# A conditional second pass over all edge chunks for neighbours outside a chunk's 40-row run, entered on a flag computed on the chip, in a GNN edge-aggregation kernel

A Trainium2 kernel in raw Bass, reviewed for correctness before it was run.

## The reference

~~~python
import numpy as np
import jax
import jax.numpy as jnp
def _softmax(x, axis=-1):
    return jax.nn.softmax(x, axis=axis)
def _gelu(x):
    return jax.nn.gelu(x, approximate=True)
def _silu(x):
    return jax.nn.silu(x)
def _sigmoid(x):
    return jax.nn.sigmoid(x)
def _layernorm(x, axis=-1, eps=1e-05):
    m = jnp.mean(x, axis=axis, keepdims=True)
    v = jnp.var(x, axis=axis, keepdims=True)
    return (x - m) / jnp.sqrt(v + eps)
def _scatter_add(tgt, idx, src, axis=0):
    return tgt.at[idx].add(src)
def _segment_sum(src, seg, n):
    return jax.ops.segment_sum(src, seg, n)
kernel_name = 'mk_gnn_preln_d1_gnn_r8_87a6ae'
def setup_inputs(seed: int=0):
    np.random.seed(seed)
    _w = jnp.asarray
    def _rec_inputs():
        import jax
        import jax.numpy as jnp
        _gk = jax.random.key(seed)
        x = -0.0005121 + 1.001 * jax.random.normal(jax.random.fold_in(_gk, 1), (6250, 64), jnp.float32)
        src = jax.random.randint(jax.random.fold_in(_gk, 2), (200000,), 0, 6250, jnp.int32)
        dst = jax.random.randint(jax.random.fold_in(_gk, 3), (200000,), 0, 6250, jnp.int32)
        _o = jnp.argsort(dst, stable=True)
        src = src[_o]
        dst = dst[_o]
        edge_attr_64 = -7.08334e-05 + 0.999895 * jax.random.normal(jax.random.fold_in(_gk, 11), (200000, 64), jnp.float32)
        return (x, src, dst, edge_attr_64)
    x, src, dst, edge_attr_64 = _rec_inputs()
    def _L0_gnn_setup():
        import jax, jax.numpy as jnp
        import numpy as np
        N_BONDS = 6250
        N_EDGES = 75000
        BOND_DIM = 64
        SPH_DIM = 64
        UNITS = 64
        key = jax.random.key(seed)
        k1, k2, k3, k4, k5 = jax.random.split(key, 5)
        bond_features = jax.random.normal(k1, (N_BONDS, BOND_DIM), dtype=jnp.float32)
        edges_sph_features = jax.random.normal(k2, (N_EDGES, SPH_DIM), dtype=jnp.float32)
        seg = jnp.sort(jax.random.randint(k3, (N_EDGES,), 0, N_BONDS, dtype=jnp.int32))
        nbr = jax.random.randint(k4, (N_EDGES,), 0, N_BONDS, dtype=jnp.int32)
        edges_neighbor = jnp.stack([seg, nbr], axis=1)
        kernel = jax.random.normal(k5, (BOND_DIM + SPH_DIM, UNITS), dtype=jnp.float32) * 0.05
        bias = jnp.zeros((UNITS,), dtype=jnp.float32)
        return {'bond_features': bond_features, 'edges_sph_features': edges_sph_features, 'edges_neighbor': edges_neighbor, 'kernel': kernel, 'bias': bias}
    _L0_gnn_all = _L0_gnn_setup()
    _L0_gnn_in = {k: v for k, v in _L0_gnn_all.items() if k in ('kernel', 'bias')}
    del _L0_gnn_all
    return {'x': x, 'src': src, 'dst': dst, 'edge_attr_64': edge_attr_64, 'L0_gnn_kernel': _L0_gnn_in['kernel'], 'L0_gnn_bias': _L0_gnn_in['bias']}
def reference(x, src, dst, edge_attr_64, L0_gnn_kernel, L0_gnn_bias):
    import jax
    import jax.numpy as jnp
    def _L0_gnn_ref(bond_features, edges_sph_features, edges_neighbor, kernel, bias):
        import jax, jax.numpy as jnp
        import numpy as np
        N_BONDS = 6250
        N_EDGES = 75000
        BOND_DIM = 64
        SPH_DIM = 64
        UNITS = 64
        gathered = bond_features[edges_neighbor[:, 1]]
        concated = jnp.concatenate([gathered, edges_sph_features], axis=-1)
        aggregated = jax.ops.segment_sum(concated, edges_neighbor[:, 0], num_segments=N_BONDS, indices_are_sorted=True)
        return aggregated @ kernel + bias
    edge_index_t = jnp.stack([src, dst], axis=1)
    h = jnp.maximum(_layernorm(x, axis=-1), 0.0)
    x = x + _L0_gnn_ref(h, edge_attr_64, edge_index_t, L0_gnn_kernel, L0_gnn_bias)
    return x
_drawn_inputs = setup_inputs
def setup_inputs(seed=0):
    import zlib
    import numpy as np
    out = dict(_drawn_inputs(seed))
    spreads = {'L0_gnn_bias': (0.0, 0.426)}
    factors = {}
    for name, (base, spread) in spreads.items():
        noise = np.random.default_rng([zlib.crc32(name.encode()), seed]).standard_normal(out[name].shape)
        drawn = base * np.exp(spread * noise) if base else spread * noise
        out[name] = jnp.asarray(drawn.astype(out[name].dtype))
    for name, factor in factors.items():
        out[name] = (out[name] * factor).astype(out[name].dtype)
    return out
~~~

## The kernel before

This version passed the check below.

~~~python
import concourse.bass as bass
from concourse import mybir
from contextlib import ExitStack
N_NODES, N_EDGES, F, P = 6250, 200000, 64, 128
HI = -(-N_NODES // P)
LAST = N_NODES - (HI - 1) * P
CHUNK_J = 8
CHUNK = CHUNK_J * P
CHUNKS = N_EDGES // CHUNK
REST_P = (N_EDGES - CHUNKS * CHUNK) // CHUNK_J
SPAN = 40
Z_COLS = F + SPAN
HALF_J = CHUNK_J // 2
TURNS = (CHUNKS + 1) // 2
SRC, REL, AWAY, DST = range(4)
ACC_ROWS = N_NODES + P
def gnn_kernel(nc, x, src, dst, attr, kern, bias, out):
    fp32, i32 = mybir.dt.float32, mybir.dt.int32
    ALU, ACT, AX = mybir.AluOpType, mybir.ActivationFunctionType, mybir.AxisListType
    assert CHUNKS % 2 == 1 and REST_P * CHUNK_J == N_EDGES - CHUNKS * CHUNK
    ctx = ExitStack()
    with ctx:
        def sb(name, shape, dt):
            return ctx.enter_context(nc.sbuf_tensor(name, shape, dt))
        def pb(name, shape, dt):
            return ctx.enter_context(nc.psum_tensor(name, shape, dt))
        def sem(name):
            return ctx.enter_context(nc.semaphore(name))
        xres = sb("xres", [P, HI, F], fp32)
        tab = sb("tab", [P, CHUNKS + 1, 4, CHUNK_J], fp32)
        base_row = sb("base_row", [1, CHUNKS + 1], i32)
        ident = sb("ident", [P, P], fp32)
        before = sb("before", [P, P], fp32)
        iota_span = sb("iota_span", [P, SPAN], fp32)
        spare_row = sb("spare_row", [P, 1], fp32)
        ones = sb("ones", [P, 1], fp32)
        w_h = sb("w_h", [F, F], fp32)
        bias_b = sb("bias_b", [P, F], fp32)
        cover = sb("cover", [P, 3], fp32)
        bad = sb("bad", [1, 1], i32)
        z = [sb(f"z{b}", [P, CHUNK_J, Z_COLS], fp32) for b in range(2)]
        w_rows = [sb(f"w_rows{b}", [Z_COLS, F], fp32) for b in range(2)]
        cur = [sb(f"cur{b}", [P, 4, CHUNK_J], fp32) for b in range(2)]
        same = sb("same", [P, CHUNK_J, P], fp32)
        earlier = sb("earlier", [P, CHUNK_J, P], fp32)
        dup = sb("dup", [P, CHUNK_J], fp32)
        zt = sb("zt", [Z_COLS, CHUNK_J, P], fp32)
        y = [sb(f"y{b}", [P, CHUNK_J, F], fp32) for b in range(2)]
        to_row = [sb(f"to_row{b}", [P, CHUNK_J], i32) for b in range(2)]
        acc_in = sb("acc_in", [P, CHUNK_J, HI, F], fp32)
        zeros = acc_in[:, 0, :, :]
        ln = acc_in[:, 1, :, :]
        ln_sq = acc_in[:, 2, :, :]
        hw = acc_in[:, 3, :, :]
        ht = acc_in[0:F, 4:6, :, :].rearrange("p a b c -> p (a b c)")[:, 0:HI * P]
        chunk_rows = acc_in[:, 6:8, :, :].rearrange("p a b c -> p (a b c)")
        dst_chunk = chunk_rows[:, 0:2 * CHUNK].bitcast(i32).rearrange("p (g e) -> p g e", e=CHUNK)
        src_chunk = chunk_rows[:, 2 * CHUNK:4 * CHUNK].bitcast(i32).rearrange("p (g e) -> p g e", e=CHUNK)
        chunk_f = sb("chunk_f", [P, 2, 2, CHUNK], fp32)
        base_f = sb("base_f", [P, 2], fp32)
        ln_m = sb("ln_m", [P, HI], fp32)
        ln_var = sb("ln_var", [P, HI], fp32)
        ln_rstd = sb("ln_rstd", [P, HI], fp32)
        ps_t = pb("ps_t", [P, 2, HALF_J, P], fp32)
        ps_z = pb("ps_z", [P, 2, HALF_J, P], fp32)
        ps_y = pb("ps_y", [P, 2, CHUNK_J, F], fp32)
        ps_p = pb("ps_p", [P, 2, 512], fp32)
        acc = [nc.dram_tensor(f"acc{j}", [ACC_ROWS, F], fp32, kind="Internal").ap() for j in range(CHUNK_J)]
        hw_dram = nc.dram_tensor("hw_dram", [N_NODES, F], fp32, kind="Internal").ap()
        base_b = sb("base_b", [P, CHUNKS + 1], fp32)
        in_run = chunk_f[:, :, :, :].rearrange("p a b c -> p (a b c)")[:, 0:(CHUNKS + 1) * CHUNK_J].rearrange(
            "p (c j) -> p c j", j=CHUNK_J)
        def turned_bank(i):
            t = (ps_t, ps_z)[i % 2]
            return t[:, :, :, :].rearrange("p a b c -> p (a b) c")
        def ps_y_bank(i):
            return ps_y[:, i, :, :].rearrange("p j f -> p (j f)")
        chunk_in = sem("chunk_in")
        hw_part = sem("hw_part")
        base_turned = sem("base_turned")
        step1, step2, step3 = sem("earlier_ready"), sem("dup_ready"), sem("move_ready")
        rest_clear = sem("rest_clear")
        base_in = sem("base_in")
        base_ready = sem("base_ready")
        x_clear = sem("x_clear")
        x_in = sem("x_in")
        w_in = sem("w_in")
        bias_in = sem("bias_in")
        zero_ready = sem("zero_ready")
        zeroed = [sem(f"zeroed{j}") for j in range(CHUNK_J)]
        consts = sem("consts")
        dve = sem("dve")
        ln_centred = sem("ln_centred")
        ln_squared = sem("ln_squared")
        ln_var_ready = sem("ln_var_ready")
        ln_std = sem("ln_std")
        h_ready = sem("h_ready")
        ht_ready = sem("ht_ready")
        ht_kept = sem("ht_kept")
        hw_ready = sem("hw_ready")
        hw_stored = sem("hw_stored")
        rows_ready = sem("rows_ready")
        turned = sem("turned")
        turned_kept = sem("turned_kept")
        covered = sem("covered")
        total = sem("total")
        bad_ready = sem("bad_ready")
        z_landed = [sem(f"z_landed{b}") for b in range(2)]
        w_landed = [sem(f"w_landed{b}") for b in range(2)]
        cur_ready = sem("cur_ready")
        span_ready = sem("span_ready")
        t_ready = sem("t_ready")
        m_ready = sem("m_ready")
        z_ready = sem("z_ready")
        z_kept = sem("z_kept")
        y_ready = sem("y_ready")
        y_kept = sem("y_kept")
        row_ready = sem("row_ready")
        added = [sem(f"added{j}") for j in range(CHUNK_J)]
        acc_landed = [sem(f"acc_landed{j}") for j in range(CHUNK_J)]
        out_ready = sem("out_ready")
        stored = sem("stored")
        full = CHUNKS * CHUNK
        dst_c = dst[0:full].rearrange("(c e) -> c e", e=CHUNK)
        src_c = src[0:full].rearrange("(c e) -> c e", e=CHUNK)
        attr_c = attr[0:full, :].rearrange("(c p j) f -> c p j f", p=P, j=CHUNK_J)
        attr_rest = attr[full:N_EDGES, :].rearrange("(p j) f -> p j f", j=CHUNK_J)
        def blocks_of(t):
            return t[0:(HI - 1) * P, :].rearrange("(b p) f -> p b f", p=P), t[(HI - 1) * P:N_NODES, :]
        def until(eng, semaphore, value):
            if not isinstance(value, int) or value > 0:
                eng.wait_ge(semaphore, value)
        def chunks(eng, body):
            body(0, 0, P)
            body(0, 1, P)
            with eng.Fori(1, TURNS - 1) as turn:
                body(turn, 0, P)
                body(turn, 1, P)
            body(TURNS - 1, 0, P)
            body(TURNS - 1, 1, REST_P)
        groups = ((0, P), (1, CHUNKS + 1 - P))
        block = ctx.enter_context(nc.Block())
        @block.sync
        def _(sp):
            sp.wait_ge(rest_clear, 2)
            for rows, arr, arr_c in ((src_chunk, src, src_c), (dst_chunk, dst, dst_c)):
                sp.dma_start(rows[:, 0, :], arr_c[0:P, :]).then_inc(chunk_in, 16)
                sp.dma_start(rows[0:CHUNKS - P, 1, :], arr_c[P:CHUNKS, :]).then_inc(chunk_in, 16)
                sp.dma_start(rows[CHUNKS - P:CHUNKS - P + 1, 1, 0:N_EDGES - full],
                             arr[full:N_EDGES].rearrange("(a e) -> a e", a=1)).then_inc(chunk_in, 16)
            with nc.allow_non_contiguous_dma(reason="one word per chunk"):
                sp.dma_start(base_row[0:1, 0:CHUNKS], dst_c[:, 0:1].rearrange("c a -> a c")).then_inc(base_in, 16)
            sp.dma_start(base_row[0:1, CHUNKS:CHUNKS + 1],
                         dst[full:full + 1].rearrange("(a e) -> a e", a=1)).then_inc(base_in, 16)
            for b in range(2):
                sp.dma_start(w_rows[b][0:F, :], kern[F:2 * F, :]).then_inc(w_in, 16)
            def load_attr(turn, b, n):
                c = turn * 2 + b
                until(sp, z_ready, 2 * (c - 1))
                piece = attr_rest if n == REST_P else attr_c[c, :, :, :]
                sp.dma_start(z[b][0:n, :, 0:F], piece).then_inc(z_landed[b], 16)
            def load_run(turn, b, n):
                c = turn * 2 + b
                base = sp.value_load(base_row[0:1, bass.ds(c, 1)], min_val=0, max_val=N_NODES - SPAN)
                until(sp, y_ready, c - 1)
                sp.dma_start(w_rows[b][F:Z_COLS, :], hw_dram[bass.ds(base, SPAN), :]).then_inc(w_landed[b], 16)
            def load(turn, b, n):
                load_attr(turn, b, n)
                load_run(turn, b, n)
            load_attr(0, 0, P)
            load_attr(0, 1, P)
            for j in range(CHUNK_J):
                if j == 0:
                    sp.wait_ge(zero_ready, 1)
                most = acc[j][0:HI * P, :].rearrange("(p b) f -> p b f", p=P)
                sp.dma_start(most, zeros).then_inc(zeroed[j], 16)
                sp.dma_start(acc[j][HI * P:ACC_ROWS, :], zeros[0:ACC_ROWS - HI * P, 0, :]).then_inc(zeroed[j], 16)
                if j == 0:
                    sp.wait_ge(hw_part, -(-HI // CHUNK_J))
                    most, last = blocks_of(hw_dram)
                    sp.dma_start(most, hw[:, 0:HI - 1, :]).then_inc(hw_stored, 16)
                    sp.dma_start(last, hw[0:LAST, HI - 1, :]).then_inc(hw_stored, 16)
            sp.wait_ge(base_ready, 1)
            sp.wait_ge(hw_stored, 32)
            load_run(0, 0, P)
            load_run(0, 1, P)
            with sp.Fori(1, TURNS - 1) as turn:
                load(turn, 0, P)
                load(turn, 1, P)
            load(TURNS - 1, 0, P)
            load(TURNS - 1, 1, REST_P)
            for j in range(CHUNK_J):
                sp.wait_ge(added[j], 16 * (CHUNKS + 1))
                most, last = blocks_of(acc[j])
                sp.dma_start(acc_in[:, j, 0:HI - 1, :], most).then_inc(acc_landed[j], 16)
                sp.dma_start(acc_in[0:LAST, j, HI - 1, :], last).then_inc(acc_landed[j], 16)
            most, last = blocks_of(out)
            sp.wait_ge(out_ready, 1)
            sp.dma_start(most, xres[:, 0:HI - 1, :]).then_inc(stored, 16)
            sp.dma_start(last, xres[0:LAST, HI - 1, :]).then_inc(stored, 16)
            sp.wait_ge(stored, 32)
        @block.gpsimd
        def _(pool):
            pos = dict(allow_small_or_imprecise_dtypes=True)
            nc.gpsimd.memset(src_chunk[:, 1, :], -1).then_inc(rest_clear, 1)
            nc.gpsimd.memset(dst_chunk[:, 1, :], -1).then_inc(rest_clear, 1)
            nc.gpsimd.memset(zeros, 0.0).then_inc(zero_ready, 1)
            nc.gpsimd.memset(ones[:, :], 1.0)
            nc.gpsimd.memset(before[:, :], 1.0)
            nc.gpsimd.memset(ident[:, :], 0.0).then_inc(consts, 1)
            pool.wait_ge(consts, 1)
            nc.gpsimd.affine_select(out=ident[:, :], in_=ident[:, :], pattern=[[-1, P]], base=0,
                                    channel_multiplier=1, compare_op=ALU.not_equal, fill=1.0)
            nc.gpsimd.affine_select(out=before[:, :], in_=before[:, :], pattern=[[-1, P]], base=0,
                                    channel_multiplier=1, compare_op=ALU.is_gt, fill=0.0)
            nc.gpsimd.iota(iota_span[:, :], pattern=[[1, SPAN]], base=0, channel_multiplier=0, **pos)
            nc.gpsimd.iota(spare_row[:, :], pattern=[[1, 1]], base=N_NODES, channel_multiplier=1,
                           **pos).then_inc(consts, 1)
            def add(turn, b, n):
                c = turn * 2 + b
                pool.wait_ge(row_ready, c + 1)
                pool.wait_ge(y_kept, c + 1)
                for j in range(CHUNK_J):
                    if isinstance(c, int) and c == 0:
                        pool.wait_ge(zeroed[j], 32)
                    until(pool, added[j], 16 * c)
                    pool.nop(nofuse=True)
                    nc.gpsimd.indirect_dma_start(
                        out=acc[j][:, :], out_offset=bass.IndirectOffsetOnAxis(ap=to_row[b][0:n, j:j + 1], axis=0),
                        in_=y[b][0:n, j, :], in_offset=None, compute_op=ALU.add).then_inc(added[j], 16)
            chunks(pool, add)
        @block.scalar
        def _(act):
            act.wait_ge(x_clear, 1)
            most, last = blocks_of(x)
            act.dma_start(xres[:, 0:HI - 1, :], most).then_inc(x_in, 16)
            act.dma_start(xres[0:LAST, HI - 1, :], last).then_inc(x_in, 16)
            act.dma_start(w_h[:, :], kern[0:F, :]).then_inc(w_in, 16)
            act.dma_start(bias_b[:, :], bias.rearrange("(a f) -> a f", a=1).broadcast_to([P, F])).then_inc(bias_in, 16)
            act.wait_ge(ln_centred, 1)
            nc.scalar.square(ln_sq, ln).then_inc(ln_squared, 1)
            act.wait_ge(ln_var_ready, 1)
            nc.scalar.sqrt(ln_rstd[:, :], ln_var[:, :]).then_inc(ln_std, 1)
            for i, b in enumerate(range(0, HI, HALF_J)):
                n = min(HALF_J, HI - b)
                act.wait_ge(ht_ready, i + 1)
                nc.scalar.copy(ht[:, b * P:(b + n) * P], ps_p[0:F, i % 2, 0:n * P]).then_inc(ht_kept, 1)
            for i, b in enumerate(range(0, HI, CHUNK_J)):
                n = min(CHUNK_J, HI - b)
                act.wait_ge(hw_ready, i + 1)
                last = nc.scalar.copy(hw[:, b:b + n, :].rearrange("p b f -> p (b f)"), ps_y_bank(i % 2)[:, 0:n * F])
                last.then_inc(hw_part, 1)
            def keep(turn, b, n):
                c = turn * 2 + b
                for h in range(2):
                    act.wait_ge(z_ready, 2 * c + h + 1)
                    if h == 0:
                        until(act, y_ready, c)
                    nc.scalar.copy(zt[:, h * HALF_J:(h + 1) * HALF_J, 0:n],
                                   ps_z[0:Z_COLS, h, :, 0:n]).then_inc(z_kept, 1)
                act.wait_ge(y_ready, c + 1)
                for j in range(CHUNK_J):
                    until(act, added[j], 16 * (c - 1))
                nc.scalar.copy(y[b][0:n, :, :], ps_y[0:n, b, :, :]).then_inc(y_kept, 1)
            chunks(act, keep)
        @block.vector
        def _(vec):
            links = [0]
            def link(ins):
                links[0] += 1
                ins.then_inc(dve, 1)
                vec.wait_ge(dve, links[0])
            nc.vector.memset(xres[:, HI - 1, :], 0.0).then_inc(x_clear, 1)
            nc.vector.memset(cover[:, :], 0.0)
            vec.wait_ge(x_in, 32)
            link(nc.vector.tensor_reduce(ln_m[:, :], xres[:, :, :], AX.X, ALU.add))
            link(nc.vector.tensor_scalar(ln_m[:, :], ln_m[:, :], 1.0 / F, None, ALU.mult))
            nc.vector.tensor_tensor(ln, xres[:, :, :], ln_m[:, :].unsqueeze(2).broadcast_to([P, HI, F]),
                                    ALU.subtract).then_inc(ln_centred, 1)
            vec.wait_ge(ln_squared, 1)
            link(nc.vector.tensor_reduce(ln_var[:, :], ln_sq, AX.X, ALU.add))
            nc.vector.tensor_scalar(ln_var[:, :], ln_var[:, :], 1.0 / F, 1e-5, ALU.mult,
                                    ALU.add).then_inc(ln_var_ready, 1)
            vec.wait_ge(ln_std, 1)
            link(nc.vector.reciprocal(ln_rstd[:, :], ln_rstd[:, :]))
            link(nc.vector.tensor_tensor(ln, ln, ln_rstd[:, :].unsqueeze(2).broadcast_to([P, HI, F]), ALU.mult))
            nc.vector.tensor_scalar(ln, ln, 0.0, None, ALU.max).then_inc(h_ready, 1)
            vec.wait_ge(base_in, 32)
            nc.vector.tensor_scalar(base_row[:, :], base_row[:, :], float(N_NODES - SPAN), None,
                                    ALU.min).then_inc(base_ready, 1)
            vec.wait_ge(chunk_in, 96)
            link(nc.vector.tensor_scalar(base_f[:, :], dst_chunk[:, :, 0], float(N_NODES - SPAN), None, ALU.min))
            for g, n in groups:
                nc.vector.tensor_copy(chunk_f[:, 0, g, :], src_chunk[:, g, :])
                nc.vector.tensor_copy(chunk_f[:, 1, g, :], dst_chunk[:, g, :]).then_inc(rows_ready, 1)
            vec.wait_ge(consts, 2)
            for q, section in enumerate((SRC, DST)):
                for g, n in groups:
                    i = 2 * q + g
                    vec.wait_ge(turned, i + 1)
                    nc.vector.tensor_copy(tab[:, g * P:g * P + n, section, :].rearrange("p c j -> p j c"),
                                          turned_bank(i)[:, :, 0:n]).then_inc(turned_kept, 1)
            vec.wait_ge(base_turned, 1)
            vec.wait_ge(turned_kept, 4)
            link(nc.vector.tensor_copy(base_b[:, :], ps_p[:, 0, 0:CHUNKS + 1]))
            link(nc.vector.tensor_tensor(tab[:, :, REL, :], tab[:, :, DST, :],
                                         base_b[:, :].unsqueeze(2).broadcast_to([P, CHUNKS + 1, CHUNK_J]),
                                         ALU.subtract))
            link(nc.vector.tensor_scalar(tab[:, :, AWAY, :], tab[:, :, SRC, :], -1.0, spare_row[:, 0:1], ALU.mult,
                                         ALU.add))
            link(nc.vector.tensor_scalar(in_run, tab[:, :, REL, :], 0.0, SPAN - 1.0, ALU.max, ALU.min))
            link(nc.vector.tensor_tensor(in_run, in_run, tab[:, :, REL, :], ALU.is_equal))
            link(nc.vector.tensor_reduce(cover[:, 0:1], in_run[:, 0:CHUNKS, :], AX.XY, ALU.add))
            link(nc.vector.tensor_reduce(cover[0:REST_P, 1:2], in_run[0:REST_P, CHUNKS, :], AX.X, ALU.add))
            nc.vector.tensor_reduce(cover[:, 2:3], cover[:, 0:2], AX.X, ALU.add).then_inc(covered, 1)
            vec.wait_ge(total, 1)
            nc.vector.tensor_scalar(bad[0:1, 0:1], ps_p[0:1, 1, 0:1], N_EDGES - 0.5, None, ALU.is_lt).then_inc(bad_ready, 1)
            def fetch(c, b):
                nc.vector.tensor_copy(cur[b][:, :, :].rearrange("p s j -> p (s j)"),
                                      tab[:, bass.ds(c, 1), :, :].rearrange("p c s j -> p (c s j)")
                                      ).then_inc(cur_ready, 1)
            def compare(turn, b, n):
                c = turn * 2 + b
                until(vec, y_ready, c - 1)
                fetch(c, b)
                vec.wait_ge(cur_ready, c + 1)
                until(vec, z_ready, 2 * (c - 1))
                nc.vector.tensor_tensor(
                    z[b][:, :, F:Z_COLS],
                    iota_span[:, :].unsqueeze(1).broadcast_to([P, CHUNK_J, SPAN]),
                    cur[b][:, REL, :].unsqueeze(2).broadcast_to([P, CHUNK_J, SPAN]),
                    ALU.is_equal).then_inc(span_ready, 1)
                until(vec, z_ready, 2 * c)
                for h in range(2):
                    js = slice(h * HALF_J, (h + 1) * HALF_J)
                    vec.wait_ge(t_ready, 2 * c + h + 1)
                    nc.vector.tensor_tensor(same[0:n, js, 0:n], ps_t[0:n, h, :, 0:n],
                                            cur[b][0:n, SRC, js].unsqueeze(2).broadcast_to([n, HALF_J, n]),
                                            ALU.is_equal).then_inc(m_ready, 1)
                vec.wait_ge(m_ready, 2 * c + 2)
                nc.vector.tensor_tensor(earlier[0:n, :, 0:n], same[0:n, :, 0:n],
                                        before[0:n, 0:n].unsqueeze(1).broadcast_to([n, CHUNK_J, n]),
                                        ALU.mult).then_inc(step1, 1)
                vec.wait_ge(step1, c + 1)
                nc.vector.tensor_reduce(dup[0:n, :], earlier[0:n, :, 0:n], AX.X, ALU.add).then_inc(step2, 1)
                vec.wait_ge(step2, c + 1)
                nc.vector.scalar_tensor_tensor(dup[0:n, :], dup[0:n, :], 1.0, cur[b][0:n, AWAY, :], ALU.min,
                                               ALU.mult).then_inc(step3, 1)
                for j in range(CHUNK_J):
                    until(vec, added[j], 16 * (c - 1))
                vec.wait_ge(step3, c + 1)
                nc.vector.tensor_tensor(to_row[b][0:n, :], dup[0:n, :], cur[b][0:n, SRC, :],
                                        ALU.add).then_inc(row_ready, 1)
            chunks(vec, compare)
            vec.wait_ge(bias_in, 16)
            link(nc.vector.tensor_tensor(xres[:, :, :], xres[:, :, :],
                                         bias_b[:, :].unsqueeze(1).broadcast_to([P, HI, F]), ALU.add))
            for j in range(CHUNK_J):
                vec.wait_ge(acc_landed[j], 32)
                most = nc.vector.tensor_tensor(xres[:, 0:HI - 1, :], xres[:, 0:HI - 1, :],
                                               acc_in[:, j, 0:HI - 1, :], ALU.add)
                last = nc.vector.tensor_tensor(xres[0:LAST, HI - 1, :], xres[0:LAST, HI - 1, :],
                                               acc_in[0:LAST, j, HI - 1, :], ALU.add)
                if j == CHUNK_J - 1:
                    last.then_inc(out_ready, 1)
                else:
                    link(last)
        @block.tensor
        def _(pe):
            pe.wait_ge(consts, 2)
            for q in range(2):
                for g, n in groups:
                    i = 2 * q + g
                    pe.wait_ge(rows_ready, g + 1)
                    until(pe, turned_kept, i - 1)
                    for j in range(CHUNK_J):
                        last = nc.tensor.transpose(
                            turned_bank(i)[:, j, 0:n],
                            chunk_f[0:n, q, g, :].rearrange("c (p j) -> c j p", j=CHUNK_J)[:, j, :], ident[0:n, 0:n])
                    last.then_inc(turned, 1)
            for g, n in groups:
                last = nc.tensor.matmul(ps_p[:, 0, g * P:g * P + n], base_f[0:n, g:g + 1].broadcast_to([n, P]),
                                        ident[0:n, 0:n], start=True, stop=True)
            last.then_inc(base_turned, 1)
            pe.wait_ge(covered, 1)
            nc.tensor.matmul(ps_p[0:1, 1, 0:1], cover[:, 2:3], ones[:, :], start=True, stop=True).then_inc(total, 1)
            pe.wait_ge(bad_ready, 1)
            pe.wait_ge(h_ready, 1)
            for i, b in enumerate(range(0, HI, HALF_J)):
                until(pe, ht_kept, i - 1)
                for k in range(min(HALF_J, HI - b)):
                    last = nc.tensor.transpose(ps_p[0:F, i % 2, k * P:(k + 1) * P], ln[:, b + k, :], ident[:, :])
                last.then_inc(ht_ready, 1)
            pe.wait_ge(w_in, 48)
            pe.wait_ge(ht_kept, -(-HI // HALF_J))
            for i, b in enumerate(range(0, HI, CHUNK_J)):
                until(pe, hw_part, i - 1)
                for k in range(min(CHUNK_J, HI - b)):
                    last = nc.tensor.matmul(ps_y_bank(i % 2)[:, k * F:(k + 1) * F], ht[:, (b + k) * P:(b + k + 1) * P],
                                            w_h[:, :], start=True, stop=True)
                last.then_inc(hw_ready, 1)
            pe.wait_ge(hw_part, -(-HI // CHUNK_J))
            def multiply(turn, b, n):
                c = turn * 2 + b
                pe.wait_ge(cur_ready, c + 1)
                for h in range(2):
                    until(pe, m_ready, 2 * c + h - 1)
                    pe.nop(nofuse=True)
                    for k in range(HALF_J):
                        j = h * HALF_J + k
                        last = nc.tensor.matmul(ps_t[0:n, h, k, 0:n], cur[b][0:n, SRC, j:j + 1].broadcast_to([n, n]),
                                                ident[0:n, 0:n], start=True, stop=True)
                    last.then_inc(t_ready, 1)
                pe.wait_ge(z_landed[b], 16 * (turn + 1))
                pe.wait_ge(span_ready, c + 1)
                for h in range(2):
                    pe.wait_ge(m_ready, 2 * c + h + 1)
                    until(pe, z_kept, 2 * c + h - 1)
                    pe.nop(nofuse=True)
                    for k in range(HALF_J):
                        j = h * HALF_J + k
                        last = nc.tensor.matmul(ps_z[0:Z_COLS, h, k, 0:n], z[b][0:n, j, :], same[0:n, j, 0:n],
                                                start=True, stop=True)
                    last.then_inc(z_ready, 1)
                pe.wait_ge(w_landed[b], 16 * (turn + 1))
                pe.wait_ge(z_kept, 2 * c + 2)
                until(pe, y_kept, c - 1)
                pe.nop(nofuse=True)
                for j in range(CHUNK_J):
                    last = nc.tensor.matmul(ps_y[0:n, b, j, :], zt[:, j, 0:n], w_rows[b][:, :], start=True, stop=True)
                last.then_inc(y_ready, 1)
            chunks(pe, multiply)
def kernel(**inputs):
    import numpy as _np
    import concourse.bacc as _bacc
    from concourse import mybir as _mybir
    from concourse.bass_utils import run_bass_kernel_spmd as _run
    names = ["x", "src", "dst", "edge_attr_64", "L0_gnn_kernel", "L0_gnn_bias"]
    nc = _bacc.Bacc("TRN2", target_bir_lowering=False, num_devices=1)
    arrays, args = {}, []
    for name in names:
        a = _np.ascontiguousarray(inputs[name])
        arrays[f"in_{name}_dram"] = a
        args.append(nc.dram_tensor(f"in_{name}_dram", a.shape, _mybir.dt.from_np(a.dtype), kind="ExternalInput").ap())
    out = nc.dram_tensor("out_dram", (N_NODES, F), _mybir.dt.float32, kind="ExternalOutput").ap()
    gnn_kernel(nc, *args, out)
    r = _run(nc, [arrays], core_ids=[0])
    return r.results[0]["out_dram"]
~~~

## The change

The main pass serves each 1024-edge chunk from one run of 40 consecutive rows of `hw_dram`, so an edge whose neighbour lies outside that run gets only its attribute part. The flag `bad`, until now computed and not used, becomes the condition of a further pass. That pass revisits every chunk, gathers each edge's own row of `hw_dram`, zeroes the rows already served by the run, merges edges with equal targets and accumulates the result into the same eight `acc` tensors. Every engine reads `bad` itself and skips the pass when all 200000 edges were covered.

~~~diff
--- before.py
+++ after.py
@@ -118,8 +118,25 @@
         row_ready = sem("row_ready")
         added = [sem(f"added{j}") for j in range(CHUNK_J)]
         acc_landed = [sem(f"acc_landed{j}") for j in range(CHUNK_J)]
         out_ready = sem("out_ready")
+        f_cur = sem("f_cur")
+        f_idx = sem("f_idx")
+        f_clamped = sem("f_clamped")
+        f_inside = sem("f_inside")
+        f_outside = sem("f_outside")
+        f_rows = sem("f_rows")
+        f_masked = sem("f_masked")
+        f_t = sem("f_t")
+        f_m = sem("f_m")
+        f_earlier = sem("f_earlier")
+        f_dup = sem("f_dup")
+        f_move = sem("f_move")
+        f_to = sem("f_to")
+        f_y = sem("f_y")
+        f_kept = sem("f_kept")
+        f_added = sem("f_added")
+        F_ALL = 16 * CHUNK_J
         stored = sem("stored")
         full = CHUNKS * CHUNK
         dst_c = dst[0:full].rearrange("(c e) -> c e", e=CHUNK)
         src_c = src[0:full].rearrange("(c e) -> c e", e=CHUNK)
@@ -137,8 +154,15 @@
                 body(turn, 0, P)
                 body(turn, 1, P)
             body(TURNS - 1, 0, P)
             body(TURNS - 1, 1, REST_P)
+        def further(eng, body):
+            unfit = eng.value_load(bad[0:1, 0:1], min_val=0, max_val=1)
+            with eng.If(unfit > 0):
+                body(0, P)
+                with eng.Fori(1, CHUNKS) as c:
+                    body(c, P)
+                body(CHUNKS, REST_P)
         groups = ((0, P), (1, CHUNKS + 1 - P))
         block = ctx.enter_context(nc.Block())
         @block.sync
         def _(sp):
@@ -188,8 +212,11 @@
                 load(turn, 0, P)
                 load(turn, 1, P)
             load(TURNS - 1, 0, P)
             load(TURNS - 1, 1, REST_P)
+            unfit = sp.value_load(bad[0:1, 0:1], min_val=0, max_val=1)
+            with sp.If(unfit > 0):
+                sp.wait_ge(f_added, F_ALL * (CHUNKS + 1))
             for j in range(CHUNK_J):
                 sp.wait_ge(added[j], 16 * (CHUNKS + 1))
                 most, last = blocks_of(acc[j])
                 sp.dma_start(acc_in[:, j, 0:HI - 1, :], most).then_inc(acc_landed[j], 16)
@@ -228,8 +255,23 @@
                     nc.gpsimd.indirect_dma_start(
                         out=acc[j][:, :], out_offset=bass.IndirectOffsetOnAxis(ap=to_row[b][0:n, j:j + 1], axis=0),
                         in_=y[b][0:n, j, :], in_offset=None, compute_op=ALU.add).then_inc(added[j], 16)
             chunks(pool, add)
+            def add_further(c, n):
+                pool.wait_ge(f_idx, c + 1)
+                pool.nop(nofuse=True)
+                for j in range(CHUNK_J):
+                    nc.gpsimd.indirect_dma_start(
+                        out=z[0][0:n, j, 0:F], out_offset=None, in_=hw_dram,
+                        in_offset=bass.IndirectOffsetOnAxis(ap=to_row[1][0:n, j:j + 1], axis=0)).then_inc(f_rows, 16)
+                pool.wait_ge(f_to, c + 1)
+                pool.wait_ge(f_kept, c + 1)
+                pool.nop(nofuse=True)
+                for j in range(CHUNK_J):
+                    nc.gpsimd.indirect_dma_start(
+                        out=acc[j][:, :], out_offset=bass.IndirectOffsetOnAxis(ap=to_row[0][0:n, j:j + 1], axis=0),
+                        in_=y[0][0:n, j, :], in_offset=None, compute_op=ALU.add).then_inc(f_added, 16)
+            further(pool, add_further)
         @block.scalar
         def _(act):
             act.wait_ge(x_clear, 1)
             most, last = blocks_of(x)
@@ -262,8 +304,12 @@
                 for j in range(CHUNK_J):
                     until(act, added[j], 16 * (c - 1))
                 nc.scalar.copy(y[b][0:n, :, :], ps_y[0:n, b, :, :]).then_inc(y_kept, 1)
             chunks(act, keep)
+            def keep_further(c, n):
+                act.wait_ge(f_y, c + 1)
+                nc.scalar.copy(y[0][0:n, :, :], ps_y[0:n, 0, :, :]).then_inc(f_kept, 1)
+            further(act, keep_further)
         @block.vector
         def _(vec):
             links = [0]
             def link(ins):
@@ -351,8 +397,45 @@
                 vec.wait_ge(step3, c + 1)
                 nc.vector.tensor_tensor(to_row[b][0:n, :], dup[0:n, :], cur[b][0:n, SRC, :],
                                         ALU.add).then_inc(row_ready, 1)
             chunks(vec, compare)
+            for j in range(CHUNK_J):
+                vec.wait_ge(added[j], 16 * (CHUNKS + 1))
+            def compare_further(c, n):
+                until(vec, f_added, F_ALL * c)
+                nc.vector.tensor_copy(cur[0][:, :, :].rearrange("p s j -> p (s j)"),
+                                      tab[:, bass.ds(c, 1), :, :].rearrange("p c s j -> p (c s j)")
+                                      ).then_inc(f_cur, 1)
+                vec.wait_ge(f_cur, c + 1)
+                nc.vector.tensor_copy(to_row[1][:, :], cur[0][:, DST, :]).then_inc(f_idx, 1)
+                rel, outside = cur[0][:, REL, :], cur[1][:, REL, :]
+                nc.vector.tensor_scalar(outside, rel, 0.0, SPAN - 1.0, ALU.max, ALU.min).then_inc(f_clamped, 1)
+                vec.wait_ge(f_clamped, c + 1)
+                nc.vector.tensor_tensor(outside, outside, rel, ALU.is_equal).then_inc(f_inside, 1)
+                vec.wait_ge(f_inside, c + 1)
+                nc.vector.tensor_scalar(outside, outside, -1.0, 1.0, ALU.mult, ALU.add).then_inc(f_outside, 1)
+                vec.wait_ge(f_outside, c + 1)
+                vec.wait_ge(f_rows, F_ALL * (c + 1))
+                rows = z[0][0:n, :, 0:F]
+                nc.vector.tensor_tensor(rows, rows, outside[0:n, :].unsqueeze(2).broadcast_to([n, CHUNK_J, F]),
+                                        ALU.mult).then_inc(f_masked, 1)
+                vec.wait_ge(f_t, c + 1)
+                nc.vector.tensor_tensor(
+                    same[0:n, :, 0:n], ps_t[0:n, :, :, 0:n].rearrange("p h k e -> p (h k) e"),
+                    cur[0][0:n, SRC, :].unsqueeze(2).broadcast_to([n, CHUNK_J, n]), ALU.is_equal).then_inc(f_m, 1)
+                vec.wait_ge(f_m, c + 1)
+                nc.vector.tensor_tensor(earlier[0:n, :, 0:n], same[0:n, :, 0:n],
+                                        before[0:n, 0:n].unsqueeze(1).broadcast_to([n, CHUNK_J, n]),
+                                        ALU.mult).then_inc(f_earlier, 1)
+                vec.wait_ge(f_earlier, c + 1)
+                nc.vector.tensor_reduce(dup[0:n, :], earlier[0:n, :, 0:n], AX.X, ALU.add).then_inc(f_dup, 1)
+                vec.wait_ge(f_dup, c + 1)
+                nc.vector.scalar_tensor_tensor(dup[0:n, :], dup[0:n, :], 1.0, cur[0][0:n, AWAY, :], ALU.min,
+                                               ALU.mult).then_inc(f_move, 1)
+                vec.wait_ge(f_move, c + 1)
+                nc.vector.tensor_tensor(to_row[0][0:n, :], dup[0:n, :], cur[0][0:n, SRC, :],
+                                        ALU.add).then_inc(f_to, 1)
+            further(vec, compare_further)
             vec.wait_ge(bias_in, 16)
             link(nc.vector.tensor_tensor(xres[:, :, :], xres[:, :, :],
                                          bias_b[:, :].unsqueeze(1).broadcast_to([P, HI, F]), ALU.add))
             for j in range(CHUNK_J):
@@ -429,8 +512,24 @@
                 for j in range(CHUNK_J):
                     last = nc.tensor.matmul(ps_y[0:n, b, j, :], zt[:, j, 0:n], w_rows[b][:, :], start=True, stop=True)
                 last.then_inc(y_ready, 1)
             chunks(pe, multiply)
+            def multiply_further(c, n):
+                pe.wait_ge(f_cur, c + 1)
+                pe.nop(nofuse=True)
+                for j in range(CHUNK_J):
+                    last = nc.tensor.matmul(ps_t[0:n, j // HALF_J, j % HALF_J, 0:n],
+                                            cur[0][0:n, SRC, j:j + 1].broadcast_to([n, n]),
+                                            ident[0:n, 0:n], start=True, stop=True)
+                last.then_inc(f_t, 1)
+                pe.wait_ge(f_m, c + 1)
+                pe.wait_ge(f_masked, c + 1)
+                pe.nop(nofuse=True)
+                for j in range(CHUNK_J):
+                    last = nc.tensor.matmul(ps_y[0:n, 0, j, :], same[0:n, j, 0:n], z[0][0:n, j, 0:F],
+                                            start=True, stop=True)
+                last.then_inc(f_y, 1)
+            further(pe, multiply_further)
 def kernel(**inputs):
     import numpy as _np
     import concourse.bacc as _bacc
     from concourse import mybir as _mybir
~~~

## The check

The check is the build for the chip, then a run in the instruction-level simulator with its race detector on. The run must end, and the outputs must be finite and agree with the reference within bounds. The ways it can end:

A. it passes
B. a data race: two accesses to the same memory (SBUF, PSUM or DRAM) that nothing orders, a PSUM bank conflict among them
C. a semaphore race: a wait that different increments can meet, or an increment or clear that is not ordered with a wait and can change what the wait sees
D. deadlock or hang: instructions wait on each other for ever, whether the build finds the cycle, the simulator stops, or the run times out
E. NaN or inf turns up in an output or on the way
F. wrong values: finite, but they differ from the reference by more than the check allows
G. a read of memory that was never written or still holds another tile's data, or an access out of bounds
H. the build refuses the kernel: no space, an operand or instruction that the hardware rules do not allow, or a check of the builder such as low-precision accumulation
I. the chip stops the program with an error

## The review, before the run

**Which path runs.** `bad` is `total < N_EDGES - 0.5`. Here 195 full chunks give 1560 slots per partition, so 199680 over 128 partitions. The rest adds 40 × 8 = 320, for a total of 200000.
- The counts 1560 and 1568 are small integers, so the fp32 matmul with `ones` is exact. 200000 < 199999.5 is false and `bad` is 0.
- This needs every REL in 0..39. `dst` is sorted, with about 32 edges per node, so 1024 edges span about 33 nodes with a deviation near 1; 40 rows is far out in the tail. The clamp to 6210 leaves at most 6249 − 6210 = 39.
- Padding slots (−1) are left out of the sum by `in_run[0:REST_P, CHUNKS, :]`. The unused half of `cover[:, 1:2]` is zeroed by the memset.

The new pass should therefore be built but skipped.

**Ordering of the flag reads.** Only PE waits on `bad_ready`, while five engines now read `bad`. This is the first suspicion of a race.
- PE: `pe.wait_ge(bad_ready, 1)` comes before all of its chunk work.
- ACT: it waits on `y_ready`, which PE raises after that wait.
- SP: `until(sp, y_ready, c - 1)`, with c = 195, comes before its load.
- Pool: `y_kept` comes from ACT, which follows `y_ready`.
- DVE: it wrote `bad` itself, but `t_ready` from PE lies between the write and the read.

Every reader has a semaphore chain, and `bad` is never written again.

**Changes on the skipped path.** DVE now waits for `added[j]` ≥ 16·196 = 3136. Pool issues 196 accumulates per j, and SP already waited for the same value. Pool needs nothing from DVE after `row_ready`, so no cycle appears. The SP wait on `f_added` sits inside its own `If`, so zero increments cannot stall it. `dve` link counts are unaffected, because the new pass does not call `link`.

**The taken path.**
- Counts: each `f_*` compute semaphore rises once per chunk. `f_rows` and `f_added` rise by 8 × 16 = 128, and the wait on `f_rows` uses `F_ALL * (c + 1)`. The final value 128·196 = 25088 matches SP's wait. Trips are 0, 1..194 and 195.
- `z[0]`: DVE has passed `z_ready` 390 before `f_idx`, so PE's old reads are finished. Later gathers follow `f_added`, which is downstream of `f_y`.
- `cur[0]` and `to_row`: rewritten only after `until(vec, f_added, F_ALL * c)`, or after all `added` on the first trip.
- `y[0]`: ACT writes after `f_y`, which follows `f_cur` and so the previous accumulates.
- `ps_t`: DVE's last reads precede `f_cur`. `ps_y` bank 0: PE writes after `f_cur`, which implies ACT's previous copy.
- Gather and accumulate targets: eight gathers share `f_rows`, but DVE waits for the full count. Duplicates inside one accumulate go to spare rows 6250+p. This respects the Trainium skill's page "DMA: Bandwidth & Descriptors", which says repeated scatter indices in one DMA lose additions.
- Values: `outside` becomes 1 − inside. Only `hw` rows are added, so attributes are not counted twice.

**Build.**
- No SBUF or PSUM tensor is added. Sixteen semaphores bring the named total to 86, against the 256 on the core, of which some are reserved.
- `ps_t[0:n, :, :, 0:n]` merges h and k legally, since stride 512 = 4 × 128. A read across both banks already occurs in `turned_bank`.
- `is_equal` on `ps_t` has one PSUM input, and its two tensor inputs both start at partition 0. The gather's index is int32 `[n, 1]`, like the existing scatter's.

**Least trust.** The per-engine `eng.value_load` and `eng.If`, with a `Fori` nested inside, on PE, ACT, Pool and DVE. Before this, only SP loaded values, and no engine had an `If`. A builder refusal there is the main remaining risk, followed by the flag reads that rely on transitive ordering.

Chances: A 86%, B 3%, C 2%, D 2%, E 0.5%, F 1%, G 1%, H 4%, I 0.5%.

Forecast: A.

## The result

The version passed the check.

## Which parts matter

Each of these was run through the same check:

- the change without its part at lines 232 to 232 (from `@block.scalar`) of the kernel before: passed the check
- the change without its part at lines 355 to 433 (from `vec.wait_ge(bias_in, 16)`) of the kernel before: passed the check

## Why

**The new pass is not executed in the check.** The two runs with a part left out decide this.
- The first drops Pool's `add_further`. Then nothing raises `f_rows` or `f_added`. In code order, SP's `sp.wait_ge(f_added, F_ALL * (CHUNKS + 1))` stands inside its `If`, after the last `load`, and no instruction left in the program increments that semaphore. Had `bad` been 1, SP would have waited for ever. It passed.
- The second spans the insertions on the Vector and Tensor engines. Pool would then wait on `f_idx` and ACT on `f_y`, with no writer for either. It passed too.

So `unfit > 0` was false and the bodies were skipped. This agrees with the earlier version, which ignored `bad` and still matched the reference.

**Why the flag is 0.** 195 full chunks give 195 · 8 · 128 = 199680 slots and the rest gives 40 · 8 = 320. The sum is 200000, and `N_EDGES - 0.5` is 199999.5, so `ALU.is_lt` yields 0 when every slot is inside its run. Padding stays out through `in_run[0:REST_P, CHUNKS, :]`. The padded slots hold −1 from the memset of `dst_chunk`, so their REL is negative and `in_run` is 0 there; counting them would not have changed the sum.

**What orders the flag reads.** DVE writes `bad` and raises `bad_ready`; PE alone waits on it, with `pe.wait_ge(bad_ready, 1)` before its chunk work. The other engines inherit the order.
- ACT passes `act.wait_ge(y_ready, c + 1)`, which PE raises later.
- Pool passes `pool.wait_ge(y_kept, c + 1)`, raised by ACT.
- SP passes `until(sp, y_ready, c - 1)`.
- DVE passes `vec.wait_ge(t_ready, 2 * c + h + 1)`.

The race detector accepted these reads. PE's wait is the direct order, but not the only one printed: DVE raises `cur_ready` after its write of `bad`, and PE waits on that too. The kernel relies elsewhere on a later increment covering an engine's earlier write, as where the copy of `src_chunk` into `chunk_f` is covered by `rows_ready` on the next copy. No run left out the wait on `bad_ready`.

**What the skipped path still pays.** DVE now waits for `added[j]` at 16 · 196 = 3136. Pool issues 196 accumulates per `j`, so the value is reached. SP already needed it. The run without the Vector part shows this wait is not needed for the result here, since `acc_landed` already orders the final additions. SP's wait on `f_added` lies inside the `If`; one indent to the left and the skipped pass would hang on 25088 increments that never come.

**What the build accepted.** The full version shows that `value_load` and `If` around a `Fori` build on Pool, ACT, DVE and PE, with 86 named semaphores. The operands in the skipped bodies were built as well.

**What is not settled.** The runtime behaviour of the taken path is not run: the gathers through `to_row[1]`, the mask in `cur[1]`, the reuse of `z[0]`, `y[0]`, `ps_t` and `ps_y`, and the counts of 128 per chunk. By reading they balance: 128 · 196 = 25088 on both sides, and `until(vec, f_added, F_ALL * c)` closes each trip before buffers are rewritten. No run exercised that, and a fault there would pass this check.

## On a chip

The simulator pass says nothing of the taken branch on a chip, because the left-out parts show that the check's inputs never enter it. The order of the flag's write and its reads rests on semaphores attached to the producing instructions, which the PSUM page gives as the sound form. How a value load and a branch on each engine behave on the chip rests on nothing shown.

## The review in hindsight

The forecast was right. The deciding step was working out the flag, "200000 < 199999.5 is false and `bad` is 0", and concluding that the pass "should therefore be built but skipped"; the two runs with parts left out confirm it, since either would have hung with the flag set. The second sound step was following the flag from `bad_ready` on PE through `y_ready`, `y_kept` and `t_ready` to the other readers.

The concern over `eng.If` with a nested `Fori` on four engines was fair, and the build closed it. The section on the taken path counts correctly as far as it goes, but no run tests it.

## What to carry to other kernels

When a change adds a branch decided by a value computed on the chip, first work out that value for the check's inputs, because a skipped body is built but its counts and races are not exercised. Trace every engine's read of the flag back to its write, and check that waits on the body's semaphores stand inside the same condition. If the program still passes with a share of the body removed on which other engines' shares wait, the run is evidence about the skipped path only.
